# Tail of the second adjacency sweep: bias placed in PSUM by an identity matmul, and the last sums copied out by two engines

A Trainium2 kernel in raw Bass, reviewed for correctness before it was run.

## The reference

~~~python
import numpy as np
import jax
import jax.numpy as jnp
def _softmax(x, axis=-1):
    return jax.nn.softmax(x, axis=axis)
def _gelu(x):
    return jax.nn.gelu(x, approximate=True)
def _silu(x):
    return jax.nn.silu(x)
def _sigmoid(x):
    return jax.nn.sigmoid(x)
def _layernorm(x, axis=-1, eps=1e-05):
    m = jnp.mean(x, axis=axis, keepdims=True)
    v = jnp.var(x, axis=axis, keepdims=True)
    return (x - m) / jnp.sqrt(v + eps)
def _scatter_add(tgt, idx, src, axis=0):
    return tgt.at[idx].add(src)
def _segment_sum(src, seg, n):
    return jax.ops.segment_sum(src, seg, n)
kernel_name = 'mk_adj_preln_d2_adj_r2_643c5d'
def setup_inputs(seed: int=0):
    np.random.seed(seed)
    _w = jnp.asarray
    def _rec_inputs():
        import jax
        import jax.numpy as jnp
        _gk = jax.random.key(seed)
        x = -0.000929 + 1 * jax.random.normal(jax.random.fold_in(_gk, 1), (4096, 128), jnp.float32)
        _w = (1.0 + jnp.arange(4096, dtype=jnp.float32)) ** (-0.5)
        _w = _w / _w.mean()
        _pij = jnp.clip(0.00195312 * _w[:, None] * _w[None, :], 0.0, 1.0)
        _a = jax.random.uniform(jax.random.fold_in(_gk, 2), (4096, 4096)) < _pij
        _a = jnp.logical_or(_a, jnp.eye(4096, dtype=bool))
        _af = _a.astype(jnp.float32)
        _af = _af * jax.random.uniform(jax.random.fold_in(_gk, 3), (4096, 4096), jnp.float32, 0.05, 1)
        adj = _af
        return (x, adj)
    x, adj = _rec_inputs()
    def _L0_gnn_setup():
        import jax, jax.numpy as jnp
        import numpy as np
        N, E, D = (4096, 4096, 128)
        key = jax.random.key(seed)
        k1, k2 = jax.random.split(key)
        X = jax.random.normal(k1, (N, D), dtype=jnp.float32)
        H = jax.random.uniform(k2, (N, E), dtype=jnp.float32)
        return {'X': X, 'H': H}
    _L0_gnn_all = _L0_gnn_setup()
    _L0_gnn_in = {k: v for k, v in _L0_gnn_all.items() if k in ()}
    del _L0_gnn_all
    def _L1_gnn_setup():
        import jax, jax.numpy as jnp
        import numpy as np
        N = 8192
        U = 128
        AVG_DEGREE = 32
        key = jax.random.key(seed)
        kx, ka, kw = jax.random.split(key, 3)
        x = jax.random.normal(kx, (N, U), dtype=jnp.float32)
        adj = (jax.random.uniform(ka, (N, N)) < AVG_DEGREE / N).astype(jnp.float32)
        W = jax.random.normal(kw, (U, U), dtype=jnp.float32) * 0.05
        b = jnp.zeros((U,), dtype=jnp.float32)
        return {'x': x, 'adj': adj, 'W': W, 'b': b}
    _L1_gnn_all = _L1_gnn_setup()
    _L1_gnn_in = {k: v for k, v in _L1_gnn_all.items() if k in ('W', 'b')}
    del _L1_gnn_all
    return {'x': x, 'adj': adj, 'L1_gnn_W': _L1_gnn_in['W'], 'L1_gnn_b': _L1_gnn_in['b']}
def reference(x, adj, L1_gnn_W, L1_gnn_b):
    import jax
    import jax.numpy as jnp
    def _L0_gnn_ref(X, H):
        import jax, jax.numpy as jnp
        import numpy as np
        N, E, D = (4096, 4096, 128)
        msg = jnp.matmul(H.T, X)
        inv_deg = 1.0 / H.sum(axis=0)
        inv_deg = jnp.where(jnp.isinf(inv_deg), 0.0, inv_deg)
        return msg * inv_deg[:, None]
    def _L1_gnn_ref(x, adj, W, b):
        import jax, jax.numpy as jnp
        import numpy as np
        N = 8192
        U = 128
        AVG_DEGREE = 32
        adj = jax.lax.stop_gradient(adj)
        neigh1 = adj @ x
        x1 = jax.nn.swish(neigh1 @ W + b)
        neigh2 = adj @ x1
        x2 = jax.nn.swish(neigh2 @ W + b)
        return x2
    h = jnp.maximum(_layernorm(x, axis=-1), 0.0)
    x = x + _L0_gnn_ref(h, adj)
    h = jnp.maximum(_layernorm(x, axis=-1), 0.0)
    x = x + _L1_gnn_ref(h, adj, L1_gnn_W, L1_gnn_b)
    return x
_drawn_inputs = setup_inputs
def setup_inputs(seed=0):
    import zlib
    import numpy as np
    out = dict(_drawn_inputs(seed))
    spreads = {'L1_gnn_b': (0.0, 0.1)}
    factors = {}
    for name, (base, spread) in spreads.items():
        noise = np.random.default_rng([zlib.crc32(name.encode()), seed]).standard_normal(out[name].shape)
        drawn = base * np.exp(spread * noise) if base else spread * noise
        out[name] = jnp.asarray(drawn.astype(out[name].dtype))
    for name, factor in factors.items():
        out[name] = (out[name] * factor).astype(out[name].dtype)
    return out
~~~

## The kernel before

This version passed the check below.

~~~python
import concourse.bass as bass
from concourse import mybir
from contextlib import ExitStack
P = 128
N = 4096
NT = N // P
EPS = 1e-5
FLT_MAX = 3.4028234663852886e38
QUARTERS = 4
QC = N // QUARTERS
PAIRS = NT // 2
RAW1 = 5
RISE = 14
RING1 = 5
HEAD = ((0, 2), (2, 4), (4, 8), (8, 16), (16, 24), (24, 32))
HEAD_PAIRS = (0, 0, 1, 3, 5, 7)
WHOLE1 = (0, 1, 4, 7, 10, 13, 15)
WHOLE1_LAST = (0, 1, 4, 7, 10, 12, 13, 14, 15)
WHOLE1_FIRST = (0, 1, 2, 3, 4, 5, 7, 8, 10, 13, 15)
LATE_ROWS = (2, 3, 5, 8)
SPLIT_ROWS = (6, 9, 11, 12, 14) + LATE_ROWS
SB = 32
BC = QC // (P // SB)
GROUP = 512
GB = GROUP // SB
GROUPS = N // GROUP
UC = 2
QU = 4
QT = QU * UC
WHOLE3 = (0, 5, 10, 15)
DVE_EVEN, DVE_ODD = (3, 13), (3, 8, 13)
DVE_LAG = 3
SPLIT3 = tuple(j for j in range(QUARTERS * QU) if j not in WHOLE3)
RAW3 = 4
TURN = 9
TURN_OFF = 4
REST_LAG = 2
RING3 = 6
RING_OFF = 2
ORDER = (0, 1, 2, 3, 4, 5, 6, 7, 7, 6, 0, 1, 2, 3, 4, 5)
FIRST = ((0, 0), (0, 1), (0, 2), (1, 0), (1, 1), (1, 2), (0, 3), (1, 3))
PIECES = FIRST + tuple((n, q) for n in range(2, 2 * GROUPS) for q in range(QUARTERS))
SWEEP2 = GROUPS * QUARTERS
UNITS3 = QU * len(PIECES)
EARLY3 = (60, 61, 62, 63)
AHEAD3 = (1, 2)
PIECE0_AT = (44, 46, 50, 53)
PIECE0_ORDER = (0, 2, 1, 3)
COPY_FROM = 6
KEPT = range(SWEEP2, SWEEP2 + RAW3)
SP_BLOCKS, ACT_BLOCKS = (0, 1), (2, 3)
STORE_ORDER = (0, 2, 1, 3)
def build(nc, x_in, adj, w_in, b_in, out):
    f32, f32r = mybir.dt.float32, mybir.dt.float32r
    ALU, ACT = mybir.AluOpType, mybir.ActivationFunctionType
    x_tiles = x_in.rearrange("(t p) d -> p t d", p=P)
    adj_tiles = adj.rearrange("(t p) c -> p t c", p=P)
    adj_blocks = adj.rearrange("(t p) c -> p t c", p=SB)
    nodes = "(q b m c) d -> q b c m d"
    out_nodes = out.rearrange(nodes, q=QUARTERS, b=P // SB, m=QT, c=SB)
    ctx = ExitStack()
    with ctx:
        def sb(name, shape, dt=f32, into=ctx):
            return into.enter_context(nc.sbuf_tensor(name, shape, dt))
        def ps(name, shape):
            return ctx.enter_context(nc.psum_tensor(name, shape, f32))
        def sem(name):
            return ctx.enter_context(nc.semaphore(name))
        x = sb("x", [P, NT, P])
        ident = sb("ident", [P, P])
        ones = sb("ones", [P, 2])
        consts = sb("consts", [P, 3])
        f2_hi = sb("f2_hi", [P, UC * len(SPLIT3), P], f32r)
        f2_lo = sb("f2_lo", [P, UC * len(SPLIT3), P], f32r)
        f2_w = sb("f2_w", [P, UC * len(WHOLE3), P])
        stats = sb("stats", [P, 16, 6])
        mv = sb("mv", [P, NT, 2])
        norm = sb("norm", [P, 4, NT])
        deg, inv_deg = sb("deg", [P, QT]), sb("inv_deg", [P, QT])
        sweep1, sweep2, whole_tiles = ExitStack(), ExitStack(), ExitStack()
        u = sb("u", [P, QT - UC, P], into=sweep1)
        degs = sb("degs", [P, QC], into=sweep1)
        msgT = sb("msgT", [P, QC], into=sweep1)
        h = sb("h", [P, NT, P], into=sweep1)
        room = sb("room", [P, 256], into=sweep1)
        raw1 = sb("raw1", [P, RAW1, 2, QC], into=sweep1)
        h_hi = sb("h_hi", [P, 2 * len(SPLIT_ROWS), P], f32r, into=sweep1)
        h_lo = sb("h_lo", [P, 2 * len(SPLIT_ROWS), P], f32r, into=sweep1)
        a_hi = sb("a_hi", [P, RING1, QC], f32r, into=sweep1)
        a_lo = sb("a_lo", [P, RING1, QC], f32r, into=sweep1)
        early = sb("early", [P, TURN - TURN_OFF, UC, GROUP], into=sweep1)
        x_rows = sb("x_rows", [P, NT, P], into=sweep1)
        sweep1.close()
        f3_hi = sb("f3_hi", [P, UC * len(SPLIT3), P], f32r, into=sweep2)
        f3_lo = sb("f3_lo", [P, UC * len(SPLIT3), P], f32r, into=sweep2)
        f3_w = sb("f3_w", [P, UC * len(WHOLE3), P], into=sweep2)
        raw3 = {3: sb("raw3_3", [P, GB, BC], into=sweep2)}
        nT = sb("nT", [P, QC], into=sweep2)
        zs = sb("zs", [P, QT, P], into=sweep2)
        w = sb("w", [P, P], into=sweep2)
        bias = sb("bias", [P, P], into=sweep2)
        at_hi = sb("at_hi", [P, RING3, UC, GROUP], f32r, into=sweep2)
        for n in (1, 2):
            raw3[n] = sb(f"raw3_{n}", [P, GB, BC], into=sweep2)
        spare = sb("spare", [P, 256], into=sweep2)
        turned = sb("turned", [P, TURN, UC, GROUP], into=whole_tiles)
        whole_tiles.close()
        at_lo = sb("at_lo", [P, TURN, UC, GROUP], f32r, into=sweep2)
        raw3[0] = sb("raw3_0", [P, GB, BC], into=sweep2)
        sweep2.close()
        m_ps = ps("m_ps", [P, QC])
        dg = ps("dg", [P, 2, QC])
        tp = ps("tp", [P, 2, 512])
        x_loaded = [sem(f"x_loaded{b}") for b in range(len(HEAD))]
        nodes_copied = sem("nodes_copied")
        w_loaded, b_loaded = sem("w_loaded"), sem("b_loaded")
        consts_set, consts_ready = sem("consts_set"), sem("consts_ready")
        raw1_loaded = [sem(f"raw1_loaded{n}") for n in range(RAW1)]
        mv_ready = sem("mv_ready")
        norm_ready = sem("norm_ready")
        h_ready = sem("h_ready")
        h_lo_ready = sem("h_lo_ready")
        late_rounded = sem("late_rounded")
        hi1_done, lo1_done = sem("hi1_done"), sem("lo1_done")
        deg_added = sem("deg_added")
        degs_half, degs_ready = sem("degs_half"), sem("degs_ready")
        main1_done, rest1_done = sem("main1_done"), sem("rest1_done")
        half_done = sem("half_done")
        msgT_copied = sem("msgT_copied")
        msg_turned = sem("msg_turned")
        inv_ready = sem("inv_ready")
        u_ready = sem("u_ready")
        relu_done = sem("relu_done")
        h2_ready = sem("h2_ready")
        dve_step, act_step, pool_step = sem("dve_step"), sem("act_step"), sem("pool_step")
        raw3_loaded = [sem(f"raw3_loaded{n}") for n in range(RAW3)]
        t3_done = sem("t3_done")
        hi3_done = sem("hi3_done")
        lo3_pool, lo3_dve = sem("lo3_pool"), sem("lo3_dve")
        main3_done, rest3_done = sem("main3_done"), sem("rest3_done")
        n_copied = sem("n_copied")
        xw_done = sem("xw_done")
        z_ready = sem("z_ready")
        x1_split, x1_ready = sem("x1_split"), sem("x1_ready")
        silu_done = sem("silu_done")
        y_ready = sem("y_ready")
        y_out = sem("y_out")
        block = ctx.enter_context(nc.Block())
        def whole1(v):
            return v % PAIRS in {0: WHOLE1_FIRST, QUARTERS - 1: WHOLE1_LAST}.get(v // PAIRS, WHOLE1)
        splits1 = [v for v in range(QUARTERS * PAIRS) if not whole1(v)]
        def split1(v):
            return splits1.index(v)
        def split_before(v):
            return sum(s < v for s in splits1)
        def whole3(unit):
            return PIECES[unit // QU][1] * QU + unit % QU in WHOLE3
        splits3 = [unit for unit in range(UNITS3) if not whole3(unit)]
        def split3(unit):
            return splits3.index(unit)
        def by_dve(unit):
            n, q = PIECES[unit // QU]
            return q * QU + unit % QU in (DVE_ODD if n % 2 else DVE_EVEN)
        def wait_lo3(eng, unit):
            mine = [s for s in splits3 if by_dve(s) == by_dve(unit)]
            eng.wait_ge(lo3_dve if by_dve(unit) else lo3_pool, mine.index(unit) + 1)
        def lo3(eng, unit):
            s = split3(unit)
            eng.wait_ge(hi3_done, s + 1)
            return eng.tensor_tensor(at_lo[:, place(unit)], turned_tile(unit), at_hi[:, ring3(s)].bitcast(f32),
                                     ALU.subtract)
        def place(unit):
            return (unit + TURN_OFF) % TURN
        def ring3(s):
            return (s + RING_OFF) % RING3
        def turned_tile(unit):
            if by_dve(unit):
                return dg[:, 1, :].rearrange("p (m r) -> p m r", m=UC)
            return turned[:, place(unit)]
        def last_unit(n):
            return max(QU * i + QU - 1 for i in range(len(PIECES)) if PIECES[i][0] == n)
        def first_unit(n):
            return min(QU * i for i in range(len(PIECES)) if PIECES[i][0] == n)
        def piece_loads(i):
            return i // RAW3 + (1 if i < SWEEP2 else 0)
        def pair_of(n):
            return n // 2
        def group_after(unit, later, hurried):
            ends = [n for n in range(2 * GROUPS) if last_unit(n) == unit - (hurried if n == GROUPS - 1 else later)]
            return ends[0] if ends else None
        def compact(tiles, kind):
            return UC * kind.index(tiles // UC) + tiles % UC
        def split_tiles(q):
            return sum(UC for j in SPLIT3 if j < q * QU)
        def turned_free(eng, unit):
            back = unit - TURN
            if back >= 0:
                if whole3(back):
                    eng.wait_ge(main3_done, back + 1)
                else:
                    eng.wait_ge(rest3_done, split3(back) + 1)
            elif place(unit) < TURN_OFF:
                eng.wait_ge(rest1_done, len(splits1))
            if by_dve(unit):
                earlier = [s for s in splits3 if by_dve(s) and s < unit]
                if earlier:
                    wait_lo3(eng, earlier[-1])
                else:
                    eng.wait_ge(degs_ready, QUARTERS)
        def raw3_free(eng, i):
            if i == 0:
                eng.wait_ge(h_ready, NT)
                eng.wait_ge(nodes_copied, QUARTERS * (P // SB))
            elif i in (1, 2):
                eng.wait_ge(main1_done, splits1[-1] + 1)
                eng.wait_ge(lo1_done, 2 * len(splits1))
                eng.wait_ge(rest1_done, len(splits1))
            elif i == 3:
                eng.wait_ge(main1_done, QUARTERS * PAIRS - 2)
                eng.wait_ge(deg_added, QUARTERS * PAIRS - 2)
            elif i >= RAW3:
                eng.wait_ge(t3_done, QU * (i - RAW3 + 1))
        def load3(eng, i, blocks):
            n, q = PIECES[i]
            rows = slice(ORDER[n] * GB, (ORDER[n] + 1) * GB)
            raw3_free(eng, i)
            for b in blocks:
                eng.dma_start(raw3[i % RAW3][b * SB:(b + 1) * SB],
                              adj_blocks[:, rows, q * QC + b * BC:q * QC + (b + 1) * BC])\
                   .then_inc(raw3_loaded[i % RAW3], 16)
        def parts(r):
            return (0, 1) if r == GROUPS - 1 else (0,)
        def tiles(r, part):
            n = QT // len(parts(r))
            return slice(part * n, (part + 1) * n)
        def m_tiles(r, part):
            return m_ps[:, :].rearrange("p (t d) -> p t d", d=P)[:, tiles(r, part)]
        def store(eng, r, part, blocks):
            q, m = ORDER[2 * r] // 2, tiles(r, part)
            eng.wait_ge(y_ready, r - QUARTERS + part + 1)
            for b in blocks:
                eng.dma_start(out_nodes[q, b][:, m], x[b * SB:(b + 1) * SB, q * QT:(q + 1) * QT][:, m])\
                   .then_inc(y_out, 16)
        def head_parts(v):
            return [b for b in range(len(HEAD)) if HEAD_PAIRS[b] == v]
        def turned_nodes(dst, half=None):
            blocks = slice(0, P // SB) if half is None else slice(2 * half, 2 * half + 2)
            return dst.rearrange("p (m b c) -> p b m c", b=P // SB, c=SB)[:, blocks]
        def natural(src):
            return src.rearrange("p (b m c) -> p b m c", m=QT, c=SB)
        @block.sync
        def _(sp):
            def load1(v):
                q, k = v // PAIRS, v % PAIRS
                if v >= RAW1:
                    back = v - RAW1
                    sp.wait_ge(deg_added, back + 1)
                    if whole1(back):
                        sp.wait_ge(main1_done, back + 1)
                    else:
                        sp.wait_ge(lo1_done, 2 * split1(back) + 2)
                sp.dma_start(raw1[:, v % RAW1], adj_tiles[:, 2 * k:2 * k + 2, q * QC:(q + 1) * QC])\
                  .then_inc(raw1_loaded[v % RAW1], 16)
            for v in range(QUARTERS * PAIRS):
                for b in head_parts(v):
                    lo, hi = HEAD[b]
                    sp.dma_start(x_rows[:, lo:hi], x_tiles[:, lo:hi]).then_inc(x_loaded[b], 16)
                load1(v)
            for i in range(1, len(PIECES)):
                if i not in KEPT:
                    load3(sp, i, SP_BLOCKS)
            for r in range(QUARTERS, GROUPS - 1):
                store(sp, r, 0, STORE_ORDER)
            for part in parts(GROUPS - 1):
                store(sp, GROUPS - 1, part, SP_BLOCKS)
            sp.wait_ge(y_out, 16 * (P // SB) * sum(len(parts(n)) for n in range(QUARTERS, GROUPS)))
        @block.tensor
        def _(pe):
            def main1(v, half):
                q, k = v // PAIRS, v % PAIRS
                cols = slice(half * 512, (half + 1) * 512)
                acc = m_ps[:, cols]
                if half == 0:
                    pe.wait_ge(raw1_loaded[v % RAW1], 16 * (v // RAW1 + 1))
                    if whole1(v):
                        pe.wait_ge(h_ready, 2 * k + 2)
                    else:
                        pe.wait_ge(h_lo_ready, SPLIT_ROWS.index(k) + 1)
                if k == 0 and q > 0:
                    pe.wait_ge(msgT_copied, 2 * (q - 1) + half + 1)
                for i in range(2):
                    first = k == 0 and i == 0
                    if whole1(v):
                        last = k == PAIRS - 1 and i == 1 and whole1(v - 1)
                        mm = pe.matmul(acc, h[:, 2 * k + i], raw1[:, v % RAW1, i, cols], start=first, stop=last)
                    else:
                        r, s = 2 * SPLIT_ROWS.index(k) + i, 2 * split1(v) + i
                        if half == 0:
                            pe.wait_ge(hi1_done, s + 1)
                        pe.matmul(acc, h_hi[:, r], a_hi[:, s % RING1, cols], start=first, stop=False)
                        mm = pe.matmul(acc, h_lo[:, r], a_hi[:, s % RING1, cols], start=False, stop=False)
                if half == 1:
                    mm.then_inc(main1_done, 1)
                elif k == PAIRS - 1 and whole1(v - 1):
                    mm.then_inc(half_done, 1)
            def rest1(v, half):
                k = v % PAIRS
                cols = slice(half * 512, (half + 1) * 512)
                for i in range(2):
                    r, s = 2 * SPLIT_ROWS.index(k) + i, 2 * split1(v) + i
                    if half == 0:
                        pe.wait_ge(lo1_done, s + 1)
                    mm = pe.matmul(m_ps[:, cols], h_hi[:, r], a_lo[:, s % RING1, cols], start=False,
                                   stop=k == PAIRS - 2 and i == 1)
                if half == 0 and k == PAIRS - 2:
                    mm.then_inc(half_done, 1)
                if half == 1:
                    mm.then_inc(rest1_done, 1)
            def pair1(v):
                before = v % PAIRS > 0 and not whole1(v - 1)
                if v % PAIRS == PAIRS - 1:
                    for half in range(2):
                        main1(v, half)
                        if before:
                            rest1(v - 1, half)
                else:
                    main1(v, 0)
                    main1(v, 1)
                    if before:
                        rest1(v - 1, 0)
                        rest1(v - 1, 1)
            def turn_message(q, part):
                if part == 0:
                    pe.wait_ge(degs_ready, q + 1)
                    pe.wait_ge(u_ready, 2 * q)
                    for m in range(QT):
                        mm = pe.matmul(tp[:, 1, m:m + 1], degs[:, m * P:(m + 1) * P],
                                       ones[:, 0:1], start=True, stop=True)
                    mm.then_inc(msg_turned, 1)
                    pe.wait_ge(msgT_copied, 2 * q + 2)
                else:
                    pe.wait_ge(inv_ready, q + 1)
                for m in range(QT // 2):
                    t = part * (QT // 2) + m
                    mm = pe.transpose(tp[:, part, m * P:(m + 1) * P], msgT[:, t * P:(t + 1) * P], ident[:, :])
                mm.then_inc(msg_turned, 1)
            def main3(unit):
                n, q = PIECES[unit // QU]
                j = q * QU + unit % QU
                f_hi, f_lo, f_w = (f2_hi, f2_lo, f2_w) if n < GROUPS else (f3_hi, f3_lo, f3_w)
                acc = dg[:, 0, (n % 2) * 512:(n % 2 + 1) * 512]
                first = unit == first_unit(n)
                if first and n < 2:
                    pe.wait_ge(degs_half, QUARTERS)
                elif first:
                    pe.wait_ge(n_copied, n - 1)
                if n == 0 and unit % QU == 0:
                    pe.wait_ge(h2_ready, q + 1)
                if n == GROUPS and unit % QU == 0:
                    pe.wait_ge(x1_ready, q + 1)
                if whole3(unit):
                    pe.wait_ge(t3_done, unit + 1)
                    for c in range(UC):
                        mm = pe.matmul(acc, f_w[:, UC * WHOLE3.index(j) + c], turned[:, place(unit), c],
                                       start=first and c == 0, stop=False)
                else:
                    s, r = ring3(split3(unit)), UC * SPLIT3.index(j)
                    pe.wait_ge(hi3_done, split3(unit) + 1)
                    for c in range(UC):
                        pe.matmul(acc, f_hi[:, r + c], at_hi[:, s, c], start=first and c == 0, stop=False)
                        mm = pe.matmul(acc, f_lo[:, r + c], at_hi[:, s, c], start=False, stop=False)
                mm.then_inc(main3_done, 1)
            def rest3(unit):
                n, q = PIECES[unit // QU]
                r = UC * SPLIT3.index(q * QU + unit % QU)
                f_hi = f2_hi if n < GROUPS else f3_hi
                wait_lo3(pe, unit)
                for c in range(UC):
                    mm = pe.matmul(dg[:, 0, (n % 2) * 512:(n % 2 + 1) * 512], f_hi[:, r + c], at_lo[:, place(unit), c],
                                   start=False, stop=unit + 1 == last_unit(n) and c == UC - 1)
                mm.then_inc(rest3_done, 1)
            def xw(r):
                pe.wait_ge(n_copied, 2 * r + 2)
                pe.wait_ge(z_ready, r)
                if r > QUARTERS:
                    pe.wait_ge(y_ready, r - QUARTERS)
                if r == 0:
                    pe.wait_ge(w_loaded, 16)
                for part in parts(r):
                    for m in range(QT)[tiles(r, part)]:
                        mm = pe.matmul(m_ps[:, m * P:(m + 1) * P], nT[:, m * P:(m + 1) * P], w[:, :],
                                       start=True, stop=True)
                    mm.then_inc(xw_done, 1)
            pe.wait_ge(consts_ready, 1)
            for _ in range(RISE):
                pe.matmul(tp[:, 0, 0:P], ident[:, :], ident[:, :], start=True, stop=True)
            for v in range(QUARTERS * PAIRS):
                pair1(v)
                if v >= PAIRS and v % PAIRS == 2:
                    turn_message(v // PAIRS - 1, 0)
                if v >= PAIRS and v % PAIRS == (8 if v // PAIRS == QUARTERS - 1 else 9):
                    turn_message(v // PAIRS - 1, 1)
            for unit in range(UNITS3):
                main3(unit)
                if unit >= REST_LAG and not whole3(unit - REST_LAG):
                    rest3(unit - REST_LAG)
                if unit == 1:
                    turn_message(QUARTERS - 1, 0)
                if unit == 7:
                    turn_message(QUARTERS - 1, 1)
                ended = group_after(unit, 6, 4)
                if ended is not None and ended % 2 == 1:
                    xw(pair_of(ended))
            for unit in range(UNITS3 - REST_LAG, UNITS3):
                if not whole3(unit):
                    rest3(unit)
            xw(GROUPS - 1)
        @block.scalar
        def _(act):
            def relu(dst, src, t):
                return act.activation(dst, src, ACT.Relu, bias=norm[:, 3, t:t + 1], scale=norm[:, 2, t:t + 1])
            def norm_rows(k):
                for b in range(len(HEAD)):
                    if HEAD[b][0] == 2 * k:
                        act.wait_ge(norm_ready, b + 1)
                for t in (2 * k, 2 * k + 1):
                    if k in splits1:
                        relu(h_hi[:, 2 * SPLIT_ROWS.index(k) + t % 2], x_rows[:, t], t)
                    relu(h[:, t], x_rows[:, t], t).then_inc(h_ready, 1)
            def copy_nodes(q, b):
                rows = slice(q * QT + 2 * b, q * QT + 2 * b + 2)
                for i in range(P // SB):
                    nodes = slice(q * QT + i, (q + 1) * QT, P // SB)
                    ins = act.activation(x[b * SB:(b + 1) * SB, nodes], x_rows[i * SB:(i + 1) * SB, rows], ACT.Copy)
                ins.then_inc(nodes_copied, 1)
            def round_late(k):
                r = 2 * SPLIT_ROWS.index(k)
                act.wait_ge(h_ready, 2 * k + 2)
                act.activation(h_hi[:, r:r + 2], h[:, 2 * k:2 * k + 2], ACT.Copy).then_inc(late_rounded, 1)
            def hi1(v):
                act.wait_ge(raw1_loaded[v % RAW1], 16 * (v // RAW1 + 1))
                for i in range(2):
                    s = 2 * split1(v) + i
                    if s >= RING1:
                        act.wait_ge(main1_done, splits1[(s - RING1) // 2] + 1)
                        act.wait_ge(lo1_done, s - RING1 + 1)
                    act.activation(a_hi[:, s % RING1], raw1[:, v % RAW1, i], ACT.Copy).then_inc(hi1_done, 1)
            def copy_message(q):
                act.wait_ge(msg_turned, 3 * q)
                act.wait_ge(half_done, q + 1)
                act.activation(turned_nodes(msgT[:, :], 0), natural(m_ps[:, 0:512]), ACT.Copy).then_inc(msgT_copied, 1)
                act.wait_ge(main1_done, (q + 1) * PAIRS)
                act.wait_ge(rest1_done, split_before((q + 1) * PAIRS))
                act.activation(turned_nodes(msgT[:, :], 1), natural(m_ps[:, 512:1024]), ACT.Copy).then_inc(msgT_copied, 1)
            def relu2(q, part):
                act.wait_ge(norm_ready, len(HEAD) + q + 1)
                act.wait_ge(h2_ready, q)
                units = [q * QU + part * QU // 2 + n for n in range(QU // 2)]
                split = [j for j in units if j in SPLIT3]
                for j in units:
                    for t in range(UC * j, UC * j + UC):
                        if j in split:
                            ins = relu(u[:, compact(t, SPLIT3) - split_tiles(q)], x[:, t], t)
                        else:
                            relu(f2_w[:, compact(t, WHOLE3)], x[:, t], t)
                    if j == split[-1]:
                        ins.then_inc(act_step, 1)
                act.wait_ge(act_step, 2 * q + part + 1)
                lo, hi = UC * SPLIT3.index(split[0]), UC * SPLIT3.index(split[-1]) + UC
                act.activation(f2_hi[:, lo:hi], u[:, lo - split_tiles(q):hi - split_tiles(q)], ACT.Copy)\
                   .then_inc(relu_done, 1)
            def hi3(unit):
                s = split3(unit)
                act.wait_ge(t3_done, unit + 1)
                if s == 0:
                    act.wait_ge(main1_done, splits1[-1] + 1)
                    act.wait_ge(rest1_done, len(splits1))
                    act.wait_ge(deg_added, splits1[-1] + 1)
                if s == RING3 - RING_OFF:
                    act.wait_ge(main1_done, QUARTERS * PAIRS)
                    act.wait_ge(deg_added, QUARTERS * PAIRS)
                if s >= RING3:
                    act.wait_ge(main3_done, splits3[s - RING3] + 1)
                    wait_lo3(act, splits3[s - RING3])
                act.activation(at_hi[:, ring3(s)], turned_tile(unit), ACT.Copy).then_inc(hi3_done, 1)
            def copy_n(n):
                r = pair_of(n)
                act.wait_ge(main3_done, last_unit(n) + 1)
                act.wait_ge(rest3_done, split3(last_unit(n) - 1) + 1)
                act.wait_ge(xw_done, r) if r >= 1 else None
                half = ORDER[n] % 2
                act.activation(turned_nodes(nT[:, :], half),
                               natural(dg[:, 0, (n % 2) * 512:(n % 2 + 1) * 512]), ACT.Copy).then_inc(n_copied, 1)
            def silu(r, part=0):
                z = zs[:, tiles(r, part)]
                act.wait_ge(z_ready, r + part + 1)
                dst = z if r < QUARTERS else m_tiles(r, part)
                act.activation(dst, z, ACT.Silu).then_inc(silu_done, 1)
            def x1_hi(r):
                act.wait_ge(silu_done, r + 1)
                for mm in range(QU):
                    j, tiles = r * QU + mm, slice(UC * mm, UC * mm + UC)
                    dst = f3_w if j in WHOLE3 else f3_hi
                    at = UC * (WHOLE3 if j in WHOLE3 else SPLIT3).index(j)
                    ins = act.activation(dst[:, at:at + UC], zs[:, tiles], ACT.Copy)
                ins.then_inc(x1_split, 1)
            normed = 0
            for v in splits1:
                while normed < PAIRS and normed < v + 2:
                    norm_rows(normed)
                    normed += 1
                if v == splits1[split_before(PAIRS)]:
                    for late in LATE_ROWS:
                        round_late(late)
                if v >= PAIRS and v == splits1[split_before(v // PAIRS * PAIRS)]:
                    copy_message(v // PAIRS - 1)
                hi1(v)
                nth = split1(v) - split_before(v // PAIRS * PAIRS)
                if v >= 2 * PAIRS and nth < 2:
                    relu2(v // PAIRS - 2, nth)
                if 0 <= split1(v) - COPY_FROM < QUARTERS * (P // SB):
                    copy_nodes(*divmod(split1(v) - COPY_FROM, P // SB))
                if v in PIECE0_AT:
                    load3(act, 0, (PIECE0_ORDER[PIECE0_AT.index(v)],))
            load3(act, 1, ACT_BLOCKS)
            load3(act, 2, ACT_BLOCKS)
            relu2(QUARTERS - 2, 0)
            relu2(QUARTERS - 2, 1)
            for unit in AHEAD3:
                hi3(unit)
            copy_message(QUARTERS - 1)
            for unit in range(UNITS3):
                if not whole3(unit) and unit not in AHEAD3:
                    hi3(unit)
                i = unit // QU + RAW3 - 1
                if unit in (1, 3):
                    load3(act, 3, ACT_BLOCKS[unit // 2:unit // 2 + 1])
                if unit % QU in (0, 2) and RAW3 <= i < len(PIECES) and i not in KEPT:
                    load3(act, i, ACT_BLOCKS[unit % QU // 2:unit % QU // 2 + 1])
                if unit == 7:
                    act.dma_start(w[:, :], w_in).then_inc(w_loaded, 16)
                    act.dma_start(bias[:, :], b_in.rearrange("(a d) -> a d", a=1).to_broadcast([P, P]))\
                       .then_inc(b_loaded, 16)
                if unit in (18, 21):
                    relu2(QUARTERS - 1, (18, 21).index(unit))
                ended = group_after(unit, 6, 4)
                if ended is not None:
                    copy_n(ended)
                ended = group_after(unit, 13, 9)
                if ended is not None and ended % 2 == 1:
                    silu(pair_of(ended))
                    if ended < GROUPS:
                        x1_hi(pair_of(ended))
            copy_n(2 * GROUPS - 1)
            for part in parts(GROUPS - 1):
                silu(GROUPS - 1, part)
            for part in parts(GROUPS - 1):
                store(act, GROUPS - 1, part, ACT_BLOCKS)
        @block.vector
        def _(dve):
            count = [0]
            def step(ins):
                count[0] += 1
                ins.then_inc(dve_step, 1)
                dve.wait_ge(dve_step, count[0])
            def statistics(src, tiles, ready):
                dve.wait_ge(mv_ready, ready)
                for n, t in enumerate(tiles):
                    ins = dve.bn_stats(stats[:, n, :], src[:, t])
                step(ins)
                for n, t in enumerate(tiles):
                    ins = dve.bn_aggr(mv[:, t, :], stats[:, n, :])
                return ins
            def head(b):
                dve.wait_ge(x_loaded[b], 16)
                statistics(x_rows, range(*HEAD[b]), b).then_inc(mv_ready, 1)
            def add_degrees(v):
                src = raw1[:, v % RAW1]
                dve.wait_ge(raw1_loaded[v % RAW1], 16 * (v // RAW1 + 1))
                if v % PAIRS == 0:
                    if v > 0:
                        dve.wait_ge(degs_ready, v // PAIRS)
                    dve.tensor_copy(dg[:, :, :], src).then_inc(deg_added, 1)
                else:
                    dve.wait_ge(deg_added, v)
                    dve.tensor_tensor(dg[:, :, :], src, dg[:, :, :], ALU.add).then_inc(deg_added, 1)
            def sum_degrees(q):
                dve.wait_ge(deg_added, (q + 1) * PAIRS)
                dve.wait_ge(msg_turned, 3 * q)
                total = turned_nodes(degs[:, :])
                dve.tensor_copy(total, natural(dg[:, 0, :])).then_inc(degs_half, 1)
                dve.wait_ge(degs_half, q + 1)
                dve.tensor_tensor(total, natural(dg[:, 1, :]), total, ALU.add).then_inc(degs_ready, 1)
            def invert(q):
                total, inv, finite = (tp[:, 1, n * QT:(n + 1) * QT] for n in range(3))
                clamped = deg[:, :]
                dve.wait_ge(msg_turned, 3 * q + 1)
                step(dve.reciprocal(inv, total))
                step(dve.tensor_scalar(clamped, inv, -FLT_MAX, FLT_MAX, ALU.max, ALU.min))
                step(dve.tensor_tensor(finite, inv, clamped, ALU.is_equal))
                dve.tensor_tensor(inv_deg[:, :], clamped, finite, ALU.mult).then_inc(inv_ready, 1)
            def add_message(q, part):
                dve.wait_ge(msg_turned, 3 * q + 2 + part)
                dve.wait_ge(inv_ready, q + 1)
                if part == 0:
                    dve.wait_ge(nodes_copied, (q + 1) * (P // SB))
                for m in range(QT // 2):
                    k = part * (QT // 2) + m
                    row = x[:, q * QT + k, :]
                    ins = dve.scalar_tensor_tensor(out=row, in0=tp[:, part, m * P:(m + 1) * P],
                                                   scalar=inv_deg[:, k:k + 1], in1=row, op0=ALU.mult, op1=ALU.add)
                ins.then_inc(u_ready, 1)
            def node_statistics(q, part):
                dve.wait_ge(u_ready, 2 * q + part + 1)
                k = q * QT + part * (QT // 2)
                ins = statistics(x, range(k, k + QT // 2), len(HEAD) + q)
                if part == 1:
                    ins.then_inc(mv_ready, 1)
            def turn3(unit):
                i, m = unit // QU, unit % QU * UC
                if unit % QU == 0:
                    dve.wait_ge(raw3_loaded[i % RAW3], 16 * (P // SB) * piece_loads(i))
                turned_free(dve, unit)
                src = raw3[i % RAW3][:, :, m * SB:(m + UC) * SB].rearrange("p t (m c) -> p m t c", c=SB)
                dst = turned_tile(unit).rearrange("p m (t r) -> p m t r", r=SB)
                dve.transpose(dst, src).then_inc(t3_done, 1)
            def add_bias(r, part=0):
                m = tiles(r, part)
                dve.wait_ge(xw_done, r + part + 1)
                if r == 0:
                    dve.wait_ge(b_loaded, 16)
                if 1 <= r <= QUARTERS:
                    dve.wait_ge(x1_ready, r)
                elif r > QUARTERS:
                    dve.wait_ge(silu_done, r)
                dve.tensor_tensor(zs[:, m], m_tiles(r, part),
                                  bias[:, :].rearrange("p (a d) -> p a d", a=1)
                                  .to_broadcast([P, QT // len(parts(r)), P]), ALU.add).then_inc(z_ready, 1)
            def residual(r, part=0):
                q, m = ORDER[2 * r] // 2, tiles(r, part)
                dve.wait_ge(silu_done, r + part + 1)
                rows = x[:, q * QT:(q + 1) * QT][:, m]
                dve.tensor_tensor(rows, m_tiles(r, part), rows, ALU.add)\
                   .then_inc(y_ready, 1)
            for b in head_parts(0):
                head(b)
            for v in range(QUARTERS * PAIRS):
                add_degrees(v)
                for b in head_parts(v + 1):
                    head(b)
                q, k = v // PAIRS - 1, v % PAIRS
                if q >= 0:
                    at = (6, 7, 8, 10, 11) if q == QUARTERS - 2 else (7, 8, 9, 12, 13)
                    if k == at[0]:
                        invert(q)
                    if k == at[1]:
                        add_message(q, 0)
                    if k == at[2]:
                        node_statistics(q, 0)
                    if k == at[3]:
                        add_message(q, 1)
                    if k == at[4]:
                        node_statistics(q, 1)
                if k == PAIRS - 1:
                    sum_degrees(q + 1)
                if v in EARLY3:
                    turn3(EARLY3.index(v))
            last = QUARTERS - 1
            for unit in range(len(EARLY3), UNITS3):
                turn3(unit)
                if unit == 7:
                    invert(last)
                if unit == 8:
                    add_message(last, 0)
                if unit == 9:
                    node_statistics(last, 0)
                if unit == 12:
                    add_message(last, 1)
                if unit == 13:
                    node_statistics(last, 1)
                if by_dve(unit - DVE_LAG):
                    lo3(dve, unit - DVE_LAG).then_inc(lo3_dve, 1)
                ended = group_after(unit, 13, 9)
                if ended is not None and ended % 2 == 1:
                    add_bias(pair_of(ended))
                ended = group_after(unit, 18, 14)
                if ended is not None and ended % 2 == 1 and ended >= GROUPS:
                    residual(pair_of(ended))
            for unit in range(UNITS3 - DVE_LAG, UNITS3):
                if by_dve(unit):
                    lo3(dve, unit).then_inc(lo3_dve, 1)
            for part in parts(GROUPS - 1):
                add_bias(GROUPS - 1, part)
            for part in parts(GROUPS - 1):
                residual(GROUPS - 1, part)
        @block.gpsimd
        def _(pool):
            for n, value in enumerate((EPS, -1.0, -0.5)):
                pool.memset(consts[:, n:n + 1], value)
            pool.memset(ones[:, :], 1.0)
            pool.memset(ident[:, :], 0.0).then_inc(consts_set, 1)
            pool.wait_ge(consts_set, 1)
            pool.affine_select(out=ident[:, :], in_=ident[:, :], compare_op=ALU.not_equal, fill=1.0,
                               base=0, pattern=[[-1, P]], channel_multiplier=1).then_inc(consts_ready, 1)
            def scale_shift(lo, hi, n):
                eps, minus, power = (consts[:, m:m + 1].to_broadcast([P, hi - lo]) for m in range(3))
                pool.wait_ge(mv_ready, n + 1)
                pool.tensor_tensor(norm[:, 0, lo:hi], mv[:, lo:hi, 1], eps, ALU.add)
                pool.tensor_tensor(norm[:, 1, lo:hi], mv[:, lo:hi, 0], minus, ALU.mult).then_inc(pool_step, 1)
                pool.wait_ge(pool_step, 2 * n + 1)
                pool.tensor_tensor(norm[:, 2, lo:hi], norm[:, 0, lo:hi], power, ALU.pow).then_inc(pool_step, 1)
                pool.wait_ge(pool_step, 2 * n + 2)
                pool.tensor_tensor(norm[:, 3, lo:hi], norm[:, 1, lo:hi], norm[:, 2, lo:hi], ALU.mult)\
                    .then_inc(norm_ready, 1)
            def lo_h(k):
                r = 2 * SPLIT_ROWS.index(k)
                pool.wait_ge(h_ready, 2 * k + 2)
                if k in LATE_ROWS:
                    pool.wait_ge(late_rounded, LATE_ROWS.index(k) + 1)
                pool.tensor_tensor(h_lo[:, r:r + 2], h[:, 2 * k:2 * k + 2], h_hi[:, r:r + 2].bitcast(f32),
                                   ALU.subtract).then_inc(h_lo_ready, 1)
            def lo1(v):
                for i in range(2):
                    s = 2 * split1(v) + i
                    pool.wait_ge(hi1_done, s + 1)
                    if s >= RING1:
                        pool.wait_ge(rest1_done, (s - RING1) // 2 + 1)
                    pool.tensor_tensor(a_lo[:, s % RING1], raw1[:, v % RAW1, i], a_hi[:, s % RING1].bitcast(f32),
                                       ALU.subtract).then_inc(lo1_done, 1)
            def lo_h2(q):
                tiles = slice(split_tiles(q), split_tiles(q + 1))
                pool.wait_ge(relu_done, 2 * q + 2)
                pool.tensor_tensor(f2_lo[:, tiles], u[:, 0:split_tiles(q + 1) - split_tiles(q)],
                                   f2_hi[:, tiles].bitcast(f32), ALU.subtract).then_inc(h2_ready, 1)
            def lo_x1(r):
                pool.wait_ge(x1_split, r + 1)
                split = [mm for mm in range(QU) if r * QU + mm in SPLIT3]
                for mm in split:
                    at = UC * SPLIT3.index(r * QU + mm)
                    ins = pool.tensor_tensor(f3_lo[:, at:at + UC], zs[:, UC * mm:UC * mm + UC],
                                             f3_hi[:, at:at + UC].bitcast(f32), ALU.subtract)
                ins.then_inc(x1_ready, 1)
            for b, (lo, hi) in enumerate(HEAD[:-1]):
                scale_shift(lo, hi, b)
            for v in splits1:
                q, k = v // PAIRS, v % PAIRS
                if q == 0:
                    lo_h(k)
                if v == splits1[split_before(PAIRS)]:
                    for late in LATE_ROWS:
                        lo_h(late)
                lo1(v)
                if v == splits1[0]:
                    scale_shift(*HEAD[-1], len(HEAD) - 1)
                if q >= 1 and k == 14:
                    scale_shift((q - 1) * QT, q * QT, len(HEAD) + q - 1)
                if q >= 2 and k == 5:
                    lo_h2(q - 2)
            scale_shift((QUARTERS - 2) * QT, (QUARTERS - 1) * QT, len(HEAD) + QUARTERS - 2)
            for unit in AHEAD3:
                lo3(pool, unit).then_inc(lo3_pool, 1)
            lo_h2(QUARTERS - 2)
            for unit in range(UNITS3):
                if not whole3(unit) and not by_dve(unit) and unit not in AHEAD3:
                    lo3(pool, unit).then_inc(lo3_pool, 1)
                if unit == 15:
                    scale_shift((QUARTERS - 1) * QT, NT, len(HEAD) + QUARTERS - 1)
                if unit == 21:
                    lo_h2(QUARTERS - 1)
                ended = group_after(unit, 14, 10)
                if ended is not None and ended % 2 == 1 and ended < GROUPS:
                    lo_x1(pair_of(ended))
_INS = ["x", "adj", "L1_gnn_W", "L1_gnn_b"]
def kernel(**inputs):
    import numpy as _np
    import concourse.bacc as _bacc
    from concourse import mybir as _mybir
    from concourse.bass_utils import run_bass_kernel_spmd as _run
    nc = _bacc.Bacc("TRN2", target_bir_lowering=False, num_devices=1)
    arrays, args = {}, []
    for name in _INS:
        a = _np.ascontiguousarray(inputs[name])
        arrays[f"in_{name}_dram"] = a
        args.append(nc.dram_tensor(f"in_{name}_dram", a.shape, _mybir.dt.from_np(a.dtype), kind="ExternalInput").ap())
    args.append(nc.dram_tensor("out_dram", (N, P), _mybir.dt.float32, kind="ExternalOutput").ap())
    build(nc, *args)
    r = _run(nc, [arrays], core_ids=[0])
    return r.results[0]["out_dram"]
~~~

## The change

The change shortens the serial tail after the last adjacency group. For the last pair of groups, TensorE writes the bias into `m_ps` ahead of time with an identity matmul and accumulates `nT @ w` onto it. ScalarE can then apply Silu straight from PSUM, with no VectorE bias addition in between. The copy of the last 512 sums from `dg` to `nT` is split between ScalarE (tiles 0 to 3) and VectorE (tiles 4 to 7), so that the first four products can start sooner.

~~~diff
--- before.py
+++ after.py
@@ -137,9 +137,9 @@
         t3_done = sem("t3_done")
         hi3_done = sem("hi3_done")
         lo3_pool, lo3_dve = sem("lo3_pool"), sem("lo3_dve")
         main3_done, rest3_done = sem("main3_done"), sem("rest3_done")
-        n_copied = sem("n_copied")
+        n_copied, n_copied_dve = sem("n_copied"), sem("n_copied_dve")
         xw_done = sem("xw_done")
         z_ready = sem("z_ready")
         x1_split, x1_ready = sem("x1_split"), sem("x1_ready")
         silu_done = sem("silu_done")
@@ -234,8 +234,17 @@
             n = QT // len(parts(r))
             return slice(part * n, (part + 1) * n)
         def m_tiles(r, part):
             return m_ps[:, :].rearrange("p (t d) -> p t d", d=P)[:, tiles(r, part)]
+        def sums_half(part):
+            n, m = 2 * GROUPS - 1, tiles(GROUPS - 1, part)
+            return (turned_nodes(nT[:, :], ORDER[n] % 2)[:, :, m],
+                    natural(dg[:, 0, (n % 2) * 512:(n % 2 + 1) * 512])[:, :, m])
+        def last_sums(eng):
+            n = 2 * GROUPS - 1
+            eng.wait_ge(main3_done, last_unit(n) + 1)
+            eng.wait_ge(rest3_done, split3(last_unit(n) - 1) + 1)
+            eng.wait_ge(xw_done, GROUPS - 1)
         def store(eng, r, part, blocks):
             q, m = ORDER[2 * r] // 2, tiles(r, part)
             eng.wait_ge(y_ready, r - QUARTERS + part + 1)
             for b in blocks:
@@ -379,18 +388,26 @@
                     mm = pe.matmul(dg[:, 0, (n % 2) * 512:(n % 2 + 1) * 512], f_hi[:, r + c], at_lo[:, place(unit), c],
                                    start=False, stop=unit + 1 == last_unit(n) and c == UC - 1)
                 mm.then_inc(rest3_done, 1)
             def xw(r):
-                pe.wait_ge(n_copied, 2 * r + 2)
+                last = r == GROUPS - 1
                 pe.wait_ge(z_ready, r)
                 if r > QUARTERS:
                     pe.wait_ge(y_ready, r - QUARTERS)
                 if r == 0:
                     pe.wait_ge(w_loaded, 16)
+                if last:
+                    pe.wait_ge(b_loaded, 16)
+                    for m in range(QT):
+                        pe.matmul(m_ps[:, m * P:(m + 1) * P], ident[:, :], bias[:, :],
+                                  start=m % (512 // P) == 0, stop=False)
+                pe.wait_ge(n_copied, 2 * r + 2)
                 for part in parts(r):
+                    if part == 1:
+                        pe.wait_ge(n_copied_dve, 1)
                     for m in range(QT)[tiles(r, part)]:
                         mm = pe.matmul(m_ps[:, m * P:(m + 1) * P], nT[:, m * P:(m + 1) * P], w[:, :],
-                                       start=True, stop=True)
+                                       start=not last, stop=True)
                     mm.then_inc(xw_done, 1)
             pe.wait_ge(consts_ready, 1)
             for _ in range(RISE):
                 pe.matmul(tp[:, 0, 0:P], ident[:, :], ident[:, :], start=True, stop=True)
@@ -492,9 +509,13 @@
                 act.activation(turned_nodes(nT[:, :], half),
                                natural(dg[:, 0, (n % 2) * 512:(n % 2 + 1) * 512]), ACT.Copy).then_inc(n_copied, 1)
             def silu(r, part=0):
                 z = zs[:, tiles(r, part)]
-                act.wait_ge(z_ready, r + part + 1)
+                if r == GROUPS - 1:
+                    z = m_tiles(r, part)
+                    act.wait_ge(xw_done, r + part + 1)
+                else:
+                    act.wait_ge(z_ready, r + 1)
                 dst = z if r < QUARTERS else m_tiles(r, part)
                 act.activation(dst, z, ACT.Silu).then_inc(silu_done, 1)
             def x1_hi(r):
                 act.wait_ge(silu_done, r + 1)
@@ -550,9 +571,11 @@
                 if ended is not None and ended % 2 == 1:
                     silu(pair_of(ended))
                     if ended < GROUPS:
                         x1_hi(pair_of(ended))
-            copy_n(2 * GROUPS - 1)
+            last_sums(act)
+            dst, sums = sums_half(0)
+            act.activation(dst, sums, ACT.Copy).then_inc(n_copied, 1)
             for part in parts(GROUPS - 1):
                 silu(GROUPS - 1, part)
             for part in parts(GROUPS - 1):
                 store(act, GROUPS - 1, part, ACT_BLOCKS)
@@ -623,18 +646,18 @@
                 turned_free(dve, unit)
                 src = raw3[i % RAW3][:, :, m * SB:(m + UC) * SB].rearrange("p t (m c) -> p m t c", c=SB)
                 dst = turned_tile(unit).rearrange("p m (t r) -> p m t r", r=SB)
                 dve.transpose(dst, src).then_inc(t3_done, 1)
-            def add_bias(r, part=0):
-                m = tiles(r, part)
-                dve.wait_ge(xw_done, r + part + 1)
+            def add_bias(r):
+                m = tiles(r, 0)
+                dve.wait_ge(xw_done, r + 1)
                 if r == 0:
                     dve.wait_ge(b_loaded, 16)
                 if 1 <= r <= QUARTERS:
                     dve.wait_ge(x1_ready, r)
                 elif r > QUARTERS:
                     dve.wait_ge(silu_done, r)
-                dve.tensor_tensor(zs[:, m], m_tiles(r, part),
+                dve.tensor_tensor(zs[:, m], m_tiles(r, 0),
                                   bias[:, :].rearrange("p (a d) -> p a d", a=1)
                                   .to_broadcast([P, QT // len(parts(r)), P]), ALU.add).then_inc(z_ready, 1)
             def residual(r, part=0):
                 q, m = ORDER[2 * r] // 2, tiles(r, part)
@@ -688,10 +711,11 @@
                     residual(pair_of(ended))
             for unit in range(UNITS3 - DVE_LAG, UNITS3):
                 if by_dve(unit):
                     lo3(dve, unit).then_inc(lo3_dve, 1)
-            for part in parts(GROUPS - 1):
-                add_bias(GROUPS - 1, part)
+            last_sums(dve)
+            dst, sums = sums_half(1)
+            dve.tensor_copy(dst, sums).then_inc(n_copied_dve, 1)
             for part in parts(GROUPS - 1):
                 residual(GROUPS - 1, part)
         @block.gpsimd
         def _(pool):
~~~

## The check

The check is the build for the chip, then a run in the instruction-level simulator with its race detector on. The run must end, and the outputs must be finite and agree with the reference within bounds. The ways it can end:

A. it passes
B. a data race: two accesses to the same memory (SBUF, PSUM or DRAM) that nothing orders, a PSUM bank conflict among them
C. a semaphore race: a wait that different increments can meet, or an increment or clear that is not ordered with a wait and can change what the wait sees
D. deadlock or hang: instructions wait on each other for ever, whether the build finds the cycle, the simulator stops, or the run times out
E. NaN or inf turns up in an output or on the way
F. wrong values: finite, but they differ from the reference by more than the check allows
G. a read of memory that was never written or still holds another tile's data, or an access out of bounds
H. the build refuses the kernel: no space, an operand or instruction that the hardware rules do not allow, or a check of the builder such as low-precision accumulation
I. the chip stops the program with an error

## The review, before the run

Constants: `GROUPS` is 8, `QT` is 8, `UNITS3` is 256, and `parts(7)` is (0, 1). For n = 15, `ORDER[15]` is 5, so its half is 1.

**Bias in PSUM.**
- `xw(7)` waits for `z_ready` 7 (`add_bias` 0 to 6) and `y_ready` 3 (`residual` 4 to 6). No reader or writer of `m_ps` is left.
- `b_loaded` 16 covers `bias`, and `ident` is never overlaid.
- `start=m % (512 // P) == 0` is true for m = 0 and m = 4, once per 2 KiB bank. Tiles 1 to 3 and 5 to 7 find their written-bits clear and overwrite.
- The later `start=not last` matmuls find the bits set and add. The Trainium skill's PSUM page lists this idiom, with disjoint columns, as sound.
- `ident.T @ bias` gives the bias along the free dimension in every row, which is the right layout.

**Counts.**
- `xw_done` reaches 7 after `xw(6)`, then 8 and 9. `silu(7, part)` waits for 8 and 9, and `last_sums` waits for 7.
- `n_copied` still ends at 16, and `n_copied_dve` goes to 1 once.
- `silu_done` ends at 9 and `y_ready` at 5, which match `residual` and `store`.
- No wait cycle: the two copies need only `main3`, `rest3` and `xw(6)`, all issued by TensorE before it waits for `n_copied` 16.

**`nT`.**
- `sums_half` gives [P, 2, 4, 32] on both sides.
- ScalarE writes blocks 2 and 3 of tiles 0 to 3, and VectorE those of tiles 4 to 7. `copy_n(14)` wrote blocks 0 and 1. These are disjoint.
- Part 0 reads tiles 0 to 3 only. Part 1 waits for `n_copied_dve`.
- Overwriting `nT` is guarded by `xw_done` 7.

**`m_ps` after `xw(7)`.** Each part is exactly one bank. TensorE on part 1, ScalarE on part 0 and VectorE's `residual` stay in different banks or are ordered by `xw_done` and `silu_done`. The in-place Silu is a single ScalarE instruction.

**The `dg` reads, least trusted.**
- `last_sums(act)` and `last_sums(dve)` wait for the same three values. The last is normally `rest3_done` from `rest3(254)`, the final write to the accumulator. That closes the TensorE side.
- Nothing orders the two copies against each other. ScalarE runs `act.activation(dst, sums, ACT.Copy)` and VectorE runs `dve.tensor_copy(dst, sums)`, released by the same increment.
- Both sources are `dg[:, 0, 512:1024]`: 512 fp32 values, exactly one 2 KiB bank, on all 128 partitions.
- Slicing by m takes columns 0–127 and 256–383 for ScalarE, and 128–255 and 384–511 for VectorE. The columns differ, but the bank and all four quadrants are the same.
- The PSUM page says any two different engines on one bank and quadrant collide, ScalarE-read with VectorE-read included, even at disjoint columns.
- The old code kept engines apart by bank: `degs_half` frees `dg[:, 0]` while `dg[:, 1]` is still read, `half_done` hands over one half of `m_ps`, and `tp` uses one bank per part. This pair breaks that pattern.
- A detector that compares only bytes, or only pairs with a write, would let it through. One that follows the bank rule stops here.
- Two remedies would work: VectorE could wait for `n_copied` 16 before its copy, or one engine could do both copies.

**Numerics and initialisation.** The bias is added in fp32 before the product instead of after it, a rounding difference only. Every read element has been written.

Chances: A 0.27, B 0.62, C 0.01, D 0.02, E 0.01, F 0.03, G 0.01, H 0.02, I 0.01.

Forecast: B

## The result

The version failed with a data race.

~~~text
PsumBankConflict: PSUM bank conflict (core 0): DVE READ(dg) and the earlier Activation READ(dg) both use PSUM bank 3, partitions 0-31, and nothing orders them: the earlier instruction is Activation instruction #573 and engine DVE is only synchronized with Activation instructions through #572. Two engines may not access one 2048-byte PSUM bank within the same 32-partition quadrant at the same time, reads included and whether or not their bytes overlap (here partitions 0-127 on Activation and 0-127 on DVE): the bank is one single-ported RAM per partition and the hardware does not arbitrate. On trn2 the NEFF runs to completion and NRT reports TRAINIUM_NC_ERROR_TYPE_PSUM_COLLISION (NRT_EXEC_COMPLETED_WITH_ERR, code 1004), a colliding read can return corrupted data and a colliding Activation or DVE write is mostly dropped; measured for every pairing of a PE write, an Activation read or write and a DVE read or write in one block, clean across quadrants and across banks. Order the two with a semaphore wait, or put them on different banks. (neuron-cc's scheduler fences such pairs, in a pass concourse does not run; Tile serializes the accesses to each PSUM bank.)
Prior Instruction I-4657 : ACT Activation wait:S[xw_done]>=7 out=[dt.float32@nT_set+64:[[1024, 128], [32, 2], [128, 4], [1, 32]]] in=[dt.float32@dg_set+512:[[2048, 128], [256, 2], [1, 128]], 0, 1, 0] func=ActivationFunctionType.Copy  update:S[n_copied]++1
Current Instruction I-5856 : DVE TensorCopy wait:S[xw_done]>=7 out=[dt.float32@nT_set+576:[[1024, 128], [32, 2], [128, 4], [1, 32]]] in=[dt.float32@dg_set+640:[[2048, 128], [256, 2], [1, 128]]]  update:S[n_copied_dve]++1
~~~

## The repair

A later version passed the same check. Against the failing version:

~~~diff
--- before.py
+++ after.py
@@ -138,7 +138,7 @@
         hi3_done = sem("hi3_done")
         lo3_pool, lo3_dve = sem("lo3_pool"), sem("lo3_dve")
         main3_done, rest3_done = sem("main3_done"), sem("rest3_done")
-        n_copied, n_copied_dve = sem("n_copied"), sem("n_copied_dve")
+        n_copied = sem("n_copied")
         xw_done = sem("xw_done")
         z_ready = sem("z_ready")
         x1_split, x1_ready = sem("x1_split"), sem("x1_ready")
@@ -235,15 +235,6 @@
             return slice(part * n, (part + 1) * n)
         def m_tiles(r, part):
             return m_ps[:, :].rearrange("p (t d) -> p t d", d=P)[:, tiles(r, part)]
-        def sums_half(part):
-            n, m = 2 * GROUPS - 1, tiles(GROUPS - 1, part)
-            return (turned_nodes(nT[:, :], ORDER[n] % 2)[:, :, m],
-                    natural(dg[:, 0, (n % 2) * 512:(n % 2 + 1) * 512])[:, :, m])
-        def last_sums(eng):
-            n = 2 * GROUPS - 1
-            eng.wait_ge(main3_done, last_unit(n) + 1)
-            eng.wait_ge(rest3_done, split3(last_unit(n) - 1) + 1)
-            eng.wait_ge(xw_done, GROUPS - 1)
         def store(eng, r, part, blocks):
             q, m = ORDER[2 * r] // 2, tiles(r, part)
             eng.wait_ge(y_ready, r - QUARTERS + part + 1)
@@ -402,11 +393,9 @@
                                   start=m % (512 // P) == 0, stop=False)
                 pe.wait_ge(n_copied, 2 * r + 2)
                 for part in parts(r):
-                    if part == 1:
-                        pe.wait_ge(n_copied_dve, 1)
                     for m in range(QT)[tiles(r, part)]:
                         mm = pe.matmul(m_ps[:, m * P:(m + 1) * P], nT[:, m * P:(m + 1) * P], w[:, :],
-                                       start=not last, stop=True)
+                                       start=not last, stop=not last or (m + 1) % (512 // P) == 0)
                     mm.then_inc(xw_done, 1)
             pe.wait_ge(consts_ready, 1)
             for _ in range(RISE):
@@ -572,9 +561,7 @@
                     silu(pair_of(ended))
                     if ended < GROUPS:
                         x1_hi(pair_of(ended))
-            last_sums(act)
-            dst, sums = sums_half(0)
-            act.activation(dst, sums, ACT.Copy).then_inc(n_copied, 1)
+            copy_n(2 * GROUPS - 1)
             for part in parts(GROUPS - 1):
                 silu(GROUPS - 1, part)
             for part in parts(GROUPS - 1):
@@ -712,9 +699,6 @@
             for unit in range(UNITS3 - DVE_LAG, UNITS3):
                 if by_dve(unit):
                     lo3(dve, unit).then_inc(lo3_dve, 1)
-            last_sums(dve)
-            dst, sums = sums_half(1)
-            dve.tensor_copy(dst, sums).then_inc(n_copied_dve, 1)
             for part in parts(GROUPS - 1):
                 residual(GROUPS - 1, part)
         @block.gpsimd
~~~

## Which parts matter

Each of these was run through the same check:

- only the part of the repair at lines 405 to 409 (from `if part == 1:`) of the failing version: failed with a data race, as before
- only the part of the repair at lines 575 to 577 (from `last_sums(act)`) of the failing version: failed with a data race, as before
- the repair without its part at lines 141 to 141 (from `n_copied, n_copied_dve = sem("n_copied"), sem("n_copied_dve")`) of the failing version: passed the check
- the repair without its part at lines 238 to 246 (from `def sums_half(part):`) of the failing version: passed the check

## Why

The fault is a pair of reads of one PSUM bank on two engines. At the tail, ScalarE runs `last_sums(act)` and then `act.activation(dst, sums, ACT.Copy).then_inc(n_copied, 1)` with `sums_half(0)`. VectorE runs `last_sums(dve)` and then `dve.tensor_copy(dst, sums).then_inc(n_copied_dve, 1)` with `sums_half(1)`.

`last_sums` makes both engines wait for the same three things: `main3_done`, `rest3_done` and `xw_done`. These order each copy after TensorE's writes to the bank and its earlier reads of `nT`. No wait ahead of either copy looks at the other copy. `n_copied_dve` is waited for only by TensorE, and VectorE never waits for `n_copied`. This is what the message reports: VectorE is synchronized with ScalarE only through #572, and the copy is #573.

The bank arithmetic is short. Both sources come from `dg[:, 0, (n % 2) * 512:(n % 2 + 1) * 512]` with n = 15, so from elements 512 to 1023. The message shows ScalarE at `dg_set+512` with pattern `[256, 2], [1, 128]`, which is elements 512–639 and 768–895. VectorE starts at `dg_set+640`, which gives 640–767 and 896–1023.

The bytes are disjoint. But 512 fp32 values are 2048 bytes, one bank, and both patterns span 128 partitions. `m_ps` is allocated first and fills two banks, so if banks are handed out in that order, the second half of `dg[:, 0]` is bank 3, the bank named. The rule goes by bank and quadrant, reads included, so splitting the columns separates nothing.

The repair puts `copy_n(2 * GROUPS - 1)` back on ScalarE and deletes the VectorE copy. One engine then reads the bank in this step, so the conflict is removed and not merely hidden from the check. The waits of `copy_n(15)` are the same three that `last_sums` had, so the ordering against TensorE is unchanged.

The runs of parts narrow this down:
- Restoring `copy_n` on ScalarE alone still races, because the VectorE copy still reads bank 3 unordered.
- The change to `xw` alone still races, because both copies remain.
- Line 141 and the helpers `sums_half` and `last_sums` can stay as they were: without either part the repair passes. An unused semaphore and unused functions do no harm.

So removing the VectorE copy is the part that the conflict turns on. The other two parts follow from it by the code. Without that copy, `pe.wait_ge(n_copied_dve, 1)` would never be met. Without the whole copy on ScalarE, half of `nT` for tiles 4 to 7 would keep older sums. The deletion was not run alone, nor with only one of these.

The repair also changes `stop=True` to `stop=not last or (m + 1) % (512 // P) == 0`. No run separates this from the removed wait, so the evidence does not settle whether the check needs it once the race is gone. The bias products ahead of `xw` stay in the version that passes.

A smaller repair, not run, keeps the split: `dve.wait_ge(n_copied, 2 * GROUPS)` before the VectorE copy. It would order the two reads, and would also give up their overlap. If the `stop` flags do matter, it would not be enough.

## On a chip

It would very likely do harm on trn2: the Trainium skill's PSUM page reports a ScalarE read with a VectorE read on one bank and quadrant as raising `PSUM_COLLISION` on every execute measured, disjoint columns included, with colliding readers mostly getting wrong data. Here the wrong data would enter `nT` and from there the output rows that are computed last. How far the two copies would overlap in time on a chip is not shown, though the same waits release both.

## The review in hindsight

The review named the cause and the right letter. The step that decided it was to list who else reads `dg` once TensorE has finished: "Nothing orders the two copies against each other." It then counted the source as "512 fp32 values, exactly one 2 KiB bank, on all 128 partitions" and did not let the disjoint columns close the matter. The column ranges it worked out agree with the access patterns in the message. Comparing with the older code's habit of keeping engines apart by bank was a good second witness.

One of its two remedies, "one engine could do both copies", is what the repair does. The other was not run.

One thing it left untouched is the `stop=True` on each of the four products that accumulate in one bank. The repair changes that flag, but no run shows that it mattered.

## What to carry to other kernels

When one PSUM evacuation is split between two engines to save time, compare banks and 32-partition quadrants, not bytes: two engines' reads of disjoint columns in one bank and quadrant still conflict if nothing orders them. Waiting on the same producer orders each copy after the producer but not the copies against each other, so look for a wait from one consumer to the other. Two engines that are to work on PSUM at once need different banks, or at least different quadrants of one. When removing one half of such a split, remove its waits and restore the full copy together: by the code of this kernel, a wait left behind would never be met and a half copy would leave older sums in `nT`, though neither case was run.
